# A change to a kernel

A Trainium2 kernel in raw Bass. Each change is traced through the code before it is run; then its result is given, and at the end why.

## The inputs

From the reference program:

~~~python
kernel_name = 'mk_gnn_preln_d1_gnn_r16_8da1f6'
~~~

The reference program's inputs, by name, type and shape:

~~~text
x: float32 [6250, 64]
src: int32 [206250]
dst: int32 [206250]
edge_attr_64: float32 [206250, 64]
L0_gnn_enc_node_w: float32 [64, 64]
L0_gnn_enc_node_b: float32 [64]
L0_gnn_enc_edge_w: float32 [64, 64]
L0_gnn_enc_edge_b: float32 [64]
L0_gnn_ln_g: float32 [4, 64]
L0_gnn_ln_b: float32 [4, 64]
L0_gnn_mlp1_w: float32 [4, 64, 128]
L0_gnn_mlp1_b: float32 [4, 128]
L0_gnn_mlp_ln_g: float32 [4, 128]
L0_gnn_mlp_ln_b: float32 [4, 128]
L0_gnn_mlp2_w: float32 [4, 128, 64]
L0_gnn_mlp2_b: float32 [4, 64]
L0_gnn_t: float32 [4]
~~~

## The kernel

This version passes the check below. Parts that the changes do not touch are left out, as marked.

~~~python
from contextlib import ExitStack
import numpy as np
import concourse.bass as bass
from concourse import mybir
from concourse.alu_op_type import AluOpType as ALU
FP32 = mybir.dt.float32
BF16 = mybir.dt.bfloat16
I32 = mybir.dt.int32
ACT = mybir.ActivationFunctionType
AX = mybir.AxisListType
EPS_MSG = 1e-07
LN_EPS = 1e-05
NEG = -3.0e38
RSQRT_SEED = 0x5F3759DF
OVER = (36, 21, 20, 19, 18, 18, 17, 17, 16, 16, 16, 15, 15, 15, 15, 14, 14, 14, 14, 13, 13, 13, 13,
# ... lines 16 to 21 stand in the diff
    def __init__(self, nodes, edges, layers):
        self.N, self.E, self.L = nodes, edges, layers
        self.mid = edges // 2
# ... lines 25 to 35 left out
        self.ND = -(-nodes // 128)
        self.NN = 128 * self.ND
        assert self.ND == len(OVER) == len(EDGES) == 2 * self.pairs - 1
        self.singles = 23
        self.groups = [(b, 1) for b in range(self.singles)]
# ... lines 41 to 44 left out
        self.turn = self.ND // 2
        ends = [d // 2 if d % 2 else self.ND - 1 - d // 2 for d in range(self.ND)]
        self.sorted = ends[self.turn:] + ends[:self.turn]
        self.place = [self.sorted.index(b) for b in range(self.ND)]
        self.V = [OVER[b] for b in self.sorted]
        self.K = [EDGES[b] for b in self.sorted]
        self.S = [self.G + v for v in self.V]
        self.SP = max(self.S)
# ... lines 53 to 59 left out
        self.SB = -(-(edges + 64) // 2048)
# ... lines 61 to 72 left out
        self.at = [128 * sum(self.S[:d]) for d in range(self.ND + 1)]
        self.put = self.place[-SCATTERED:]
# ... lines 75 to 83 left out
PACK_COLS = _at
CONST = {}
_at = 0
# ... lines 87 to 93 stand in the diff
KEEP_COLS = CONST["wn"][0]
class Count:
    def __init__(self, sem):
        self.sem, self.n = sem, 0
    def __call__(self, ins, by=1):
# ... lines 99 to 101 left out
class Landed:
    def __init__(self, sem):
        self.sem, self.n = sem, 0
    def __call__(self, ins):
        ins.then_inc(self.sem, 16)
        self.n += 16
        return self.sem, self.n
def scratch(nc, S, T):
    def dram(name, shape, dt=FP32):
        T[name] = nc.dram_tensor(name, shape, dt, kind="Internal").ap()
# ... lines 112 to 118 stand in the diff
    dram("enc", [2048 * S.SB, 64])
    dram("ecell", [S.at[-1] + 128 * S.K[S.put[0]], 64])
    dram("rowc", [2, S.G, 128], BF16)
    dram("ohd", [S.ND, 128, 128 * S.ones[-1]], BF16)
def build(nc, S, T):
    PE, VE, AE, GP, SP = nc.tensor, nc.vector, nc.scalar, nc.gpsimd, nc.sync
    ND, G = S.ND, S.G
    top = ExitStack()
    def sb(name, shape, dt=FP32, ctx=None):
        return (ctx or top).enter_context(nc.sbuf_tensor(name, shape, dt))
    with top:
        sems = [top.enter_context(nc.semaphore(f"m{i}")) for i in range(56)]
        assert [s.num for s in sems] == list(range(sems[0].num, sems[0].num + len(sems)))
        names = iter(sems)
        pe_s, ve_s, ae_s = (next(names) for _ in range(3))
        ld_s = [next(names) for _ in range(8)]
        st_s = [next(names) for _ in range(8)]
        pk_s, io_s, x_s, e_s, o_s = (next(names) for _ in range(5))
        gq_s = [next(names) for _ in range(16)]
# ... lines 138 to 144 left out
        def vwait(value):
            VE.wait_ge(ve_s, value)
        def awaits(engine, *tokens):
            for token in tokens:
                engine.wait_ge(*token)
        bank = [top.enter_context(nc.psum_tensor(f"bank{i}", [128, 512], FP32)) for i in range(8)]
        keep = sb("keep", [128, KEEP_COLS])
        pack = sb("pack", [128, PACK_COLS])
        kept = {n: keep[:, a:b] for n, (a, b) in CONST.items() if b <= KEEP_COLS}
        ident, iota, be, prow, base, full, iota1, we = (
# ... lines 155 to 157 left out
        zpw = sb("zpw", [128, ND, 96])
        zp = zpw[:, :, :].bitcast(BF16)
        srt = sb("srt_t", [128, ND, 4])
# ... lines 161 to 193 left out
        def straight(steps):
            while True:
                try:
                    next(steps)
                except StopIteration as e:
                    return e.value
# ... lines 200 to 234 left out
        def scalar_norm(A, src, width, centred, out):
# ... lines 236 to 267 left out
                AE.wait_ge(ae_s, q)
            for s in (0, 1):
                q = A(AE.activation(out[:, s, 0:width], src[:, s, 0:width], ACT.Identity,
# ... lines 271 to 277 stand in the diff
            es_l = [Landed(s) for s in gq_s[0:4]]
            k_enc, k_ev, ea_at, es_at = {}, {}, {}, {}
            def load(b):
                if b >= 4:
                    SP.wait_ge(pe_s, k_enc[b - 4])
                ea_at[b] = ea_l[b % 4](SP.dma_start(
                    ea[:, b % 4, :], T["ea2"][:, 1024 * b:1024 * b + 1024]))
            for b in range(3):
                load(b)
            yield
            for b in range(S.SB):
                if b + 3 < S.SB:
                    load(b + 3)
# ... lines 291 to 298 stand in the diff
                        ea[:, b % 4, 128 * q:128 * q + 128], we, start=True, stop=True)
                k_enc[b] = P(k)
                AE.wait_ge(pe_s, k_enc[b])
                if b >= 4:
                    awaits(AE, es_at[b - 4])
                for q in (0, 1):
                    k_ev[b] = A(AE.copy(es[:, b % 4, 512 * q:512 * q + 512],
                                        bank[2 * (b % 2) + q][:, :]))
                AE.wait_ge(ae_s, k_ev[b])
                es_at[b] = es_l[b % 4](AE.dma_start(
                    T["enc"][2048 * b:2048 * b + 2048, :].rearrange("(p t) f -> p (t f)", t=16),
                    es[:, b % 4, :]))
                yield
            return [es_at[b] for b in range(S.SB - 4, S.SB)]
        def prepare():
            P, V, A = fresh()
            W = S.CH + 128
            with ExitStack() as pc:
# ... lines 317 to 321 left out
                dc, sc = ints[:, 0, :], ints[:, 1, :]
                cell, run = floats[:, 0, :], floats[:, 1, :]
# ... lines 324 to 326 left out
                dup = sb("dup", [128, S.CH + 64], BF16, pc)
                same = sb("same", [128, S.CH + 64], FP32, pc)
# ... lines 329 to 335 stand in the diff
                zo = sb("zo", [128, S.pairs, 128], FP32, pc)
                sh2 = run.bitcast(I32)
                xr = zo[:, :, :].rearrange("p j c -> p (j c)")
                rest = sb("rest", [128, S.pairs, 64], FP32, pc)
                sq = sb("sq", [128, 2, 512], FP32, pc)
# ... lines 341 to 343 left out
                one = sb("one", [128, 128], FP32, pc)
                oneb = sb("oneb", [128, 128], BF16, pc)
                lowb = sb("lowb", [128, 128], BF16, pc)
                nb = sb("nb", [128, 128], FP32, pc)
                zrow = sb("zrow", [1, 160], FP32, pc)
# ... lines 349 to 361 stand in the diff
                                                            [[0, 128], [1, S.NC]])))
                got_d = d_l(SP.dma_start(dc[:, :], bass.AP(dl, 0, [[S.CH, 128], [1, W]])))
                got_s = s_l(SP.dma_start(sc[:, :], bass.AP(T["sl2"].tensor, 0,
                                                           [[S.CH, 128], [1, W]])))
                c_l(AE.dma_start(cst[:, :], T["cst"][:, KEEP_COLS:CONST_COLS]))
                got_c = c_l(AE.dma_start(keep[:, :], T["cst"][:, 0:KEEP_COLS]))
# ... lines 368 to 374 stand in the diff
                for _ in range(24):
                    PE.matmul(bank[7][:, 0:128], one[:, :], one[:, :], start=True, stop=True)
                awaits(PE, got_c, got_x)
                groups = [(g, min(4, S.pairs - g)) for g in range(0, S.pairs, 4)]
                k_q, k_v, k_p, k_m = {}, {}, {}, {}
                def variances(i):
                    g, n = groups[i]
                    PE.wait_ge(ae_s, k_q[i])
# ... lines 383 to 387 left out
                def encode(i):
                    g, n = groups[i]
                    if i >= 2:
                        PE.wait_ge(ve_s, k_m[i - 2])
                    for j in range(g, g + n):
# ... lines 393 to 419 stand in the diff
                V(VE.memset(nod[:, 2, ND:ND + 1], float(S.E)))
                awaits(VE, got_m, got_c)
# ... lines 422 to 439 left out
                def count_rows():
# ... lines 441 to 444 left out
                    for d in range(ND):
                        awaits(VE, row_at[d])
# ... lines 447 to 457 left out
                awaits(VE, got_s, got_d)
# ... lines 459 to 499 left out
                VE.wait_ge(pe_s, k_sh)
# ... lines 501 to 519 left out
                awaits(GP, v_at)
# ... lines 521 to 536 left out
                VE.wait_ge(pe_s, k_v[len(groups) - 1])
# ... lines 538 to 541 left out
                for i, (g, n) in enumerate(groups):
                    encode_to(to_nodes + i)
                    encode(i)
                    VE.wait_ge(pe_s, k_p[i])
                    k_m[i] = V(VE.tensor_tensor(
                        zs[:, g:g + n, :].rearrange("p j (s f) -> p (j s) f", s=2),
                        bank[5 + i % 2][:, 0:128 * n].rearrange("p (a f) -> p a f", f=64),
                        mu[:, 1, 2 * g:2 * g + 2 * n][:, :, None].broadcast_to([128, 2 * n, 64]),
                        ALU.mult))
                vwait(k_m[len(groups) - 1])
                k_zo = V(VE.tensor_tensor(zo[:, :, :], zs[:, :, :], nb[:, None, :].broadcast_to(
# ... lines 553 to 577 stand in the diff
                    ints[:, :, :].bitcast(FP32), floats[:, :, :]))
                k_zero = V(VE.memset(zero, 0.0))
                vwait(k_zero)
                k = V(VE.tensor_scalar(tmp[:, :], deg, 0.0, None, ALU.is_gt))
                awaits(VE, ov_at)
# ... lines 583 to 590 stand in the diff
                for i, a in enumerate(range(0, NB, 512)):
                    w = min(512, NB - a)
                    if i >= 2:
                        PE.wait_ge(ae_s, k_b[i - 2])
                        PE.wait_ge(ve_s, k_t[i - 2])
                    PE.matmul(bank[4 + i % 2][:, 0:w], lowb[:, :], flat[:, a:a + w],
                              start=True, stop=True)
                    k = P(PE.matmul(bank[6 + i % 2][:, 0:w], oneb[:, :], flat[:, a:a + w],
                                    start=True, stop=True))
                    AE.wait_ge(pe_s, k)
# ... lines 601 to 628 stand in the diff
                vwait(k)
                k = V(VE.tensor_tensor(scan, scan, total, ALU.subtract))
                vwait(k)
                VE.wait_ge(ae_s, k_b[len(k_b) - 1])
                k = V(VE.tensor_tensor(scan, scan, before, ALU.add))
# ... lines 634 to 673 stand in the diff
                                                (srt[:, :, 1], c["real"], ALU.is_lt))):
                    if k:
                        vwait(k)
                    k = V(VE.tensor_tensor(tmp[:, :], a, b, op))
                    vwait(k)
                    k = V(VE.tensor_reduce(bad[:, 1 + i:2 + i], tmp[:, :], AX.X, ALU.max))
                vwait(k)
                k = V(VE.tensor_scalar(tmp[:, 0:S.L], tin[:, :], 0.0, None, ALU.is_le))
# ... lines 682 to 695 stand in the diff
            with ExitStack() as fc:
                z = sb("z", [128, S.pairs, 128], FP32, fc)
                npd = sb("npd", [128, ND], FP32, fc)
# ... lines 699 to 705 left out
                VE.memset(h[:, :, :], 0.0).then_inc(e_s, 1)
                VE.wait_ge(e_s, 1)
                VE.sem_clear(e_s)
# ... lines 709 to 732 left out
        def lay(z, npd, wri, dci, outi, ovi, yc):
            P, V, A = fresh()
# ... lines 735 to 738 left out
            KP, MP = ([len(ds) * v[u] for u, ds in enumerate(units)] for v in (K, M))
            assert max(KP) <= 128 and max(MP) <= 128
            rpi = sb("rpi", [128, ND], I32, yc)
            cmb = sb("cmb", [128, 2, 2, 64], I32, yc)
# ... lines 743 to 746 left out
            edge = sb("edge", [128, 2, 64 * max(KP + MP)], FP32, yc)
# ... lines 748 to 756 left out
            cb = sb("cb", [128, 2, 128 * G], BF16, yc)
            row_l, cb_l = ([Landed(s) for s in ld_s[a:a + 2]] for a in (0, 2))
            oh = sb("oh_lay", [128, 128 * S.ones[-1]], BF16, yc)
# ... lines 760 to 765 left out
            pcm = sb("pcm", [128, 2, KS], I32, yc)
# ... lines 767 to 771 left out
            ptg = sb("ptg", [128, 2, KS], I32, yc)
            prows = zpw[:, :, :].rearrange("p b c -> p (b c)")[
# ... lines 774 to 781 left out
            V(VE.tensor_scalar(wri[:, :], srt[:, :, 2], float(1), None, ALU.add))
            V(VE.tensor_scalar(outi[:, :], srt[:, :, 2], float(S.front), None, ALU.add))
            k_byk = V(VE.memset(byk[:, 128 * 65:], 0.0))
            k_rph = V(VE.tensor_scalar(rph[:, :], srt[:, :, 0], float(half), None, ALU.add))
            q = V(VE.tensor_scalar(row0[:, 1:2], prow[:, 0:1], float(KS), float(S.at[-1]),
                                   ALU.mult, ALU.add))
# ... lines 788 to 796 stand in the diff
            pieces = [0, S.singles, S.singles + 8]
            def fetch(u):
                for i, d in enumerate(units[u]):
# ... lines 800 to 804 left out
                if u >= 2:
                    awaits(GP, at["cell"][u - 2])
# ... lines 807 to 815 left out
            def fill(work, to, *waits):
# ... lines 817 to 822 left out
                AE.wait_ge(pe_s, q)
# ... lines 824 to 827 left out
            def turn_codes(u):
                kk, n = K[u], M[u]
                awaits(VE, at["cmb"][u])
                for i, d in enumerate(units[u]):
# ... lines 832 to 838 left out
                    if u:
                        VE.wait_ge(pe_s, k["turned"])
# ... lines 841 to 854 left out
            def turn_edges(u):
                awaits(PE, at["edge"][u])
                rows = edge[:, u % 2, 0:64 * KP[u]].rearrange("p (k f) -> p k f", f=64)
# ... lines 858 to 866 left out
            def spread(u):
# ... lines 868 to 871 left out
                def slots(i):
# ... lines 873 to 875 left out
                    if g >= 3:
                        VE.wait_ge(pe_s, k["put"][g - 3])
# ... lines 878 to 928 left out
            def rows(d, own):
                n = n_rows[0]
                n_rows[0] += 1
                r = n % 2
                if n >= 2:
                    VE.wait_ge(pe_s, k["turn"][n - 2])
                q = V(VE.tensor_tensor(lcf[:, r, :], own[:, 0:G], base, ALU.subtract))
                k["split", d] = V(VE.tensor_copy(ovi[:, S.voff[d]:S.voff[d + 1]],
                                                 own[:, G:S.S[d]]))
                PE.wait_ge(ve_s, q)
                if n >= 2:
                    PE.wait_ge(ae_s, k["row"][n - 2])
                k["turn"][n] = P(PE.transpose(bank[r][0:G, 0:128], lcf[:, r, :], ident))
                AE.wait_ge(pe_s, k["turn"][n])
                if n >= 2:
                    awaits(AE, at["row"][n - 2])
                k["row"][n] = A(AE.copy(rowt[0:G, r, :], bank[r][0:G, 0:128]))
                SP.wait_ge(ae_s, k["row"][n])
                if n >= 2:
                    awaits(SP, at["cb"][n - 2])
                    SP.wait_ge(ve_s, k["eq"][n - 2])
                at["row"][n] = row_l[r](SP.dma_start(T["rowc"][r], rowt[0:G, r, :]))
                awaits(SP, at["row"][n])
                at["cb"][n] = cb_l[r](SP.dma_start(cb[:, r, :], T["rowc"][r:r + 1].rearrange(
                    "o s i -> o (s i)").broadcast_to([128, 128 * G])))
                return n, d
            def compares(n, d):
                awaits(VE, at["cb"][n])
                for eight in eights:
# ... lines 958 to 960 left out
                    if eight[0] == pieces[part] and part in at["oh"]:
                        awaits(VE, at["oh"][part])
                    to = oh[:, 128 * S.ones[eight[0]]:128 * S.ones[eight[-1] + 1]]
                    if wide == 1:
                        q = V(VE.tensor_scalar(to, wave, prow[:, 0:1], None, ALU.is_equal))
                    else:
                        to = to.rearrange("p (a t i) -> p a t i", t=2, i=128)
# ... lines 968 to 992 left out
            def fetch_half(j, h):
                if j:
                    awaits(GP, at["sc"][j - 1, h])
# ... lines 996 to 999 left out
            def fetch_slots(j):
                d = S.put[j]
                u, i = S.where[d]
                if j >= 2:
                    GP.wait_ge(ve_s, k["ptg"][j - 2])
# ... lines 1005 to 1010 left out
            def targets(j):
                d, r = S.put[j], j % 2
                if j >= 2:
                    vwait(k["pick"][j - 2])
                    awaits(VE, at["sc"][j - 2, 1])
# ... lines 1016 to 1019 left out
                awaits(VE, at["pcm"][j])
# ... lines 1021 to 1028 left out
                vwait(max(q3, q))
                V(VE.tensor_scalar(psr[:, r, :], psl[:, 1, :], 1.0, None, ALU.add))
                q = V(VE.tensor_tensor(pto[:, :], pto[:, :], pval[:, :], ALU.mult))
# ... lines 1032 to 1038 stand in the diff
                targets(0)
# ... lines 1040 to 1045 stand in the diff
                            awaits(GP, at["prows"][j, h])
                            GP.wait_ge(ve_s, k["ptg"][j])
                        a = 64 * (e % half)
                        at["sc"][j, h] = sc_l[h](GP.indirect_dma_start(
                            T["ecell"], bass.IndirectOffsetOnAxis(ap=ptg[:, j % 2, e:e + 1],
                                                                  axis=0),
                            prows[:, h, a:a + 64], None))
                        if e == 5 and j:
                            fetch_half(j, 1)
                        if e == half + 5 and j + 1 < SCATTERED:
                            fetch_half(j + 1, 0)
                            targets(j + 1)
                        yield
            def pick(j):
                d, r = S.put[j], j % 2
                vwait(k["ptg"][j])
                if j:
                    vwait(k["split", S.put[j - 1]])
# ... lines 1064 to 1079 left out
            def two_to_one(many, few):
                done = object()
                while True:
                    left = [next(steps, done) for steps in (many, many, few)].count(done)
# ... lines 1084 to 1106 left out
            for u in range(len(units)):
# ... lines 1108 to 1121 left out
                put = n_put < SCATTERED and n_put in k["ptg"]
# ... lines 1123 to 1130 left out
            awaits(SP, *(at["cell"][u] for u in (last - 1, last)), *at["oh"].values(), at["z"],
# ... lines 1132 to 1134 left out
        def layer(number, args, counts, landed, link):
# ... lines 1136 to 1140 left out
            P, V, A = counts
# ... lines 1142 to 1144 left out
            both, NA, NB = bank[5], bank[6][:, 0:256], bank[6][:, 256:512]
# ... lines 1146 to 1180 left out
            def load_oh(d):
                if d % 2 in link["oh_free"]:
                    SP.wait_ge(pe_s, link["oh_free"][d % 2])
# ... lines 1184 to 1192 left out
            def passes(d, j):
                if j == 0:
                    awaits(PE, at["oh"][d])
                if d == 0:
                    awaits(PE, got_z[j])
# ... lines 1198 to 1212 left out
            def add(d, j):
                if j == 0:
                    awaits(VE, at["x"][d])
                VE.wait_ge(pe_s, k["pass"][d, j])
# ... lines 1217 to 1220 left out
                k["add"][d] = V(VE.tensor_tensor(
                    half(t, q, q + hi - lo), by_slot(gps[j % n_gp][:, 0:64 * (hi - lo)]),
                    by_slot(x_of(d, lo, hi)), ALU.add))
# ... lines 1224 to 1226 left out
            def over(d):
                awaits(VE, at["g"][d])
                row = gb[:, 64 * S.gb_at[d]:64 * (S.gb_at[d] + S.V[d])]
# ... lines 1230 to 1238 left out
            def most(d):
# ... lines 1240 to 1251 left out
                if u >= 2:
                    AE.wait_ge(ve_s, k["node", "den"][u - 2])
# ... lines 1254 to 1260 left out
            def sub(d, i):
# ... lines 1262 to 1264 left out
                if n >= EP_SLICES:
                    VE.wait_ge(pe_s, k["sums"][ring_user[n - EP_SLICES]])
# ... lines 1267 to 1275 left out
            def mul(d, i):
# ... lines 1277 to 1285 left out
                rows = ep[:, r, :, :].rearrange("p s f -> p (s f)")
# ... lines 1287 to 1293 left out
            def fold(d):
                u, i = S.where[d]
                VE.wait_ge(pe_s, k["sums"][d, len(slices(d)) - 1])
                if u >= 2:
                    vwait(k["node", "den"][u - 2])
# ... lines 1299 to 1304 left out
            def node_unit(u):
# ... lines 1306 to 1311 left out
                if u - 1 in k["node", "z"]:
                    VE.wait_ge(ae_s, k["node", "z"][u - 1])
# ... lines 1314 to 1317 left out
                k["node", "den"][u] = q_num = V(VE.scalar_tensor_tensor(
                    na[:, 2, :, :], D, EPS_MSG, Q, ALU.mult, ALU.add))
# ... lines 1320 to 1330 left out
                AE.wait_ge(pe_s, q)
# ... lines 1332 to 1336 left out
                AE.wait_ge(pe_s, q)
# ... lines 1338 to 1343 left out
                AE.wait_ge(pe_s, q)
# ... lines 1345 to 1353 left out
                VE.wait_ge(pe_s, q)
# ... lines 1355 to 1366 left out
                if u % 2 in link["rows"]:
                    awaits(VE, link["rows"][u % 2])
                vwait(q)
                to = zb[:, r, :, 0:64]
                y = na[:, 0, :, :]
                if final:
                    awaits(VE, at["xg"][blocks[-1]])
# ... lines 1374 to 1387 left out
                left = zb[:, r, :, 0:64]
                parts = zb[:, r, :, 64:160].bitcast(BF16)
                for part in range(3):
                    to = parts[:, :, 64 * part:64 * part + 64]
                    AE.wait_ge(ve_s, q)
                    q = A(AE.copy(to, left))
                    if part < 2:
# ... lines 1395 to 1397 left out
                        left = zr[:, part, :, :]
                k["node", "rows"][u] = q
            def store_rows(u):
                GP.wait_ge(ae_s, k["node", "rows"][u])
# ... lines 1402 to 1522 left out
        def general_layers(gs):
# ... lines 1524 to 1534 left out
            we, wn, bn, cen, ms = (gcst[:, slice(*CONST[n])] for n in ("we", "wn", "bn", "cen",
# ... lines 1536 to 1545 left out
            P, V, A = fresh()
            with ExitStack() as pc:
                srct = sb("srct", [128, 2 * NT], I32, pc)
                f1 = sb("f1", [128, 2 * NT], FP32, pc)
                sq = sb("gsq", [128, 512], FP32, pc)
                xr = sb("gxr", [128, 512], FP32, pc)
# ... lines 1552 to 1554 left out
                zo = sb("gzo", [128, 4, 128], FP32, pc)
                xt = h[:, :, :].rearrange("p j c -> p (j c)")
# ... lines 1557 to 1561 left out
                SP.dma_start(srct[:, :], T["src_t"]).then_inc(ld_s[0], 16)
# ... lines 1563 to 1575 left out
                SP.dma_start(xt[0:64, :], T["xt"][:, bass.ds(first_row, NP)]).then_inc(x_s, 16)
# ... lines 1577 to 1580 left out
                VE.wait_ge(ld_s[0], 16)
# ... lines 1582 to 1587 left out
                for e in (PE, VE):
                    e.wait_ge(ld_s[1], 16)
# ... lines 1590 to 1592 left out
                for g in range(0, S.pairs, 4):
# ... lines 1594 to 1598 left out
                    AE.wait_ge(pe_s, k)
# ... lines 1600 to 1607 left out
                    VE.wait_ge(pe_s, k)
# ... lines 1609 to 1625 left out
                    for s in (0, 1):
                        lo = s * NP + 128 * g
                        SP.dma_start(tbl[lo:lo + w, :].rearrange("(q p) f -> p q f", p=128),
                                     zo[:, 0:n, 64 * s:64 * s + 64]).then_inc(io_s, 16)
# ... lines 1630 to 1638 left out
            def node_pair(j, cnt, row0, n_io):
                P, V, A = cnt
                cols = slice(128 * j, 128 * j + 128)
                if "left" in nodes:
                    PE.wait_ge(ve_s, nodes["left"])
                for s in (0, 1):
                    k_t = P(PE.transpose(NA[:, 128 * s:128 * s + 128], acc2[:, s, cols], ident))
                AE.wait_ge(pe_s, k_t)
# ... lines 1647 to 1668 left out
                AE.wait_ge(pe_s, q)
# ... lines 1670 to 1674 left out
                VE.wait_ge(pe_s, k_w1)
# ... lines 1676 to 1683 left out
                AE.wait_ge(pe_s, q)
# ... lines 1685 to 1692 left out
                VE.wait_ge(pe_s, k_w2)
# ... lines 1694 to 1719 left out
            def general():
                with ExitStack() as gc:
# ... lines 1722 to 1733 left out
                    def per_edge(body, chained):
                        with VE.Fori(0, 128) as e:
                            d = VE.value_load(dn[0:1, bass.ds(e, 1)], min_val=0, max_val=2 * NP)
                            body(d, e).then_inc(e_s, 1)
                            if chained:
                                VE.wait_ge(e_s, 1)
                                VE.sem_clear(e_s)
                    def one_tile(sweep, s, t):
                        P, V, A = fresh()
                        lo = 64 * s
                        SP.dma_start(ea[lo:lo + 64, :], T["ea"][lo:lo + 64, bass.ds(t * 128, 128)]
                                     ).then_inc(ld_s[0], 16)
                        SP.dma_start(di[:, :], T["dlin"][0:1, bass.ds(
                            t * 128 + (1 + 128 * S.b_tile * s), 128)]).then_inc(ld_s[1], 16)
                        k = V(VE.tensor_copy(ic[:, :], idx[:, bass.ds(t * 2 + s, 1)]))
                        GP.wait_ge(ve_s, k)
                        GP.indirect_dma_start(ge[:, :], None, tbl, bass.IndirectOffsetOnAxis(
                            ap=ic[:, 0:1], axis=0)).then_inc(ga_s[0], 16)
                        VE.wait_ge(ld_s[1], 16)
# ... lines 1753 to 1763 left out
                        PE.wait_ge(ld_s[0], 16)
# ... lines 1765 to 1769 left out
                        AE.wait_ge(pe_s, k)
# ... lines 1771 to 1774 left out
                        VE.wait_ge(pe_s, k)
# ... lines 1776 to 1784 left out
                        VE.wait_ge(pe_s, k)
                        V(VE.tensor_copy(rr[:, :], NA[:, 0:128]))
                        per_edge(lambda d, e: VE.tensor_copy(col(rm, e), col(top_m, d)), False)
                        VE.wait_ge(e_s, 128)
# ... lines 1789 to 1792 left out
                        VE.sem_clear(e_s)
# ... lines 1794 to 1805 left out
            ov = h[:, :, :].rearrange("p j (s f) -> p j s f", s=2)
            def put_out(V, parts):
                vwait(V.n)
                for a, b in parts:
                    VE.tensor_tensor(h[:, a:b, :], xs[:, a:b, :, :].rearrange(
                        "p j s f -> p j (s f)"), z[:, a:b, :], ALU.add).then_inc(e_s, 1)
                    SP.wait_ge(e_s, 1 + out_parts.index((a, b)))
# ... lines 1813 to 1822 left out
            with nc.Fori(0, S.L) as number:
# ... lines 1824 to 1827 left out
                P, V, A = fresh()
# ... lines 1829 to 1849 left out
def lay_out(S, a):
# ... lines 1851 to 1882 left out
    def rows(v, times=1):
        v = np.asarray(v, f32)
        return np.broadcast_to(np.concatenate([v] * times), (128, times * v.size))
# ... lines 1886 to 1893 left out
    node = part + 128 * np.arange(S.ND, dtype=f32)[None]
    wrap = np.zeros((128, 128), f32)
    wrap[0, 127] = 1
    fields = {
        "ident": np.eye(128, dtype=f32), "iota": rows(np.arange(128)),
        "be": rows(p["enc_edge_b"], 2), "prow": part + 128 * np.arange(2, dtype=f32),
        "base": rows([128 * b + 1 for b, _ in S.groups]), "full": rows(S.S),
        "we": diagonal(p["enc_edge_w"]), "wn": diagonal(p["enc_node_w"]),
        "bn": rows(p["enc_node_b"], 2),
# ... lines 1903 to 1909 stand in the diff
    pack = np.stack([np.concatenate([
        diagonal(p["mlp1_w"][i]), p["mlp2_w"][i], rows(p["mlp1_b"][i], 2),
        rows(p["mlp2_b"][i], 2), rows(p["ln_g"][(i + 1) % S.L], 2),
        rows(p["ln_b"][(i + 1) % S.L], 2), p["mlp_ln_g"][i][:, None],
        p["mlp_ln_b"][i][:, None], np.broadcast_to(p["t"][i], (128, 1)),
# ... lines 1915 to 1926 left out
    S = Shapes(a["x"].shape[0], a["src"].shape[0], a["L0_gnn_t"].shape[0])
    laid = lay_out(S, a)
    nc = bacc.Bacc("TRN2", target_bir_lowering=False, num_devices=1)
    T = {k: nc.dram_tensor("in_" + k, list(v.shape), mybir.dt.from_np(v.dtype),
                           kind="ExternalInput").ap() for k, v in laid.items()}
# ... lines 1932 to 1936 left out
~~~

## The check

Each version is built for the chip and then run in the instruction-level simulator with its race detector on. The run must end, and the outputs must be finite and agree with the reference within bounds. A version can fail by a data race, a semaphore race, a deadlock, NaN or inf, wrong values, a read of memory that it has not written, or a refusal by the build. The simulator fills memory that was never written with NaN and refuses most reads of bytes that still belong to an earlier tile.

## Change 1, to the kernel above

~~~diff
--- before.py
+++ after.py
@@ -16,6 +16,8 @@
         12, 12, 12, 12, 12, 11, 11, 11, 11, 11, 10, 10, 10, 10, 9, 9, 9, 9, 8, 8, 8, 7, 7, 6, 6, 5)
 EDGES = (64,) + (54,) * 2 + (52,) * 2 + (50,) * 4 + (48,) * 8 + (46,) * 8 + (44,) * 10 + (42,) * 14
 SCATTERED = 14
+BINS, SORT = 40, 7
+assert max(OVER) < BINS - 1
 EP_SLICES, EP_SLOTS = 3, 28
 RING, GB_BLOCKS = 60, 6
 class Shapes:
@@ -87,7 +89,7 @@
 for _n, _w in (("ident", 128), ("iota", 128), ("be", 128), ("prow", 2),
                ("base", 36), ("full", 49), ("iota1", 128), ("we", 128), ("wn", 128), ("bn", 128), ("cen", 128),
                ("ms", 2), ("lower", 128), ("shift", 128), ("wrap", 128), ("node", 49),
-               ("bins", 64), ("most_v", 49), ("most_k", 49), ("real", 49)):
+               ("bins", BINS), ("at", 49), ("most_v", 49), ("most_k", 49), ("real", 49)):
     CONST[_n] = (_at, _at + _w)
     _at += _w
 CONST_COLS = _at
@@ -112,7 +114,6 @@
     dram("tbl", [2 * S.RP, 64])
     dram("slotd", [128 * S.CH, 1], I32)
     dram("ovd", [128 * S.CH, 1])
-    dram("srt", [S.NN, 4])
     dram("zraw", [S.NN, 64])
     for i in (0, 1):
         dram(f"ztab{i}", [S.RT, 160])
@@ -271,7 +272,7 @@
                                     bias=0.0 if centred else shift[:, s:s + 1],
                                     scale=root[:, s:s + 1]))
             return q
-        def encode_edges(P, A, ctx, begin):
+        def encode_edges(P, A, ctx):
             ea = sb("ea_in", [128, 4, 1024], FP32, ctx)
             es = sb("es_out", [128, 4, 1024], FP32, ctx)
             ea_l = [Landed(s) for s in st_s[0:4]]
@@ -291,8 +292,6 @@
                 awaits(PE, ea_at[b])
                 if b >= 2:
                     PE.wait_ge(ae_s, k_ev[b - 2])
-                else:
-                    awaits(PE, *begin())
                 for q in range(8):
                     k = PE.matmul(
                         bank[2 * (b % 2) + q // 4][:, 128 * (q % 4):128 * (q % 4) + 128],
@@ -329,7 +328,6 @@
                 smp = sb("smp", [128, S.NC], I32, pc)
                 rw = sb("rw", [128, 4, 576], I32, pc)
                 junk = sb("junk", [128, 3, 576], BF16, pc)
-                clr = sb("clr", [128, 64 * S.S[S.put[0]]], FP32, pc)
                 tin = sb("tin", [128, S.L], FP32, pc)
                 xt = sb("xt", [128, S.NP], FP32, pc)
                 zs = sb("zs", [128, S.pairs, 128], FP32, pc)
@@ -349,13 +347,17 @@
                 nod = sb("nod", [128, 8, ND + 1], FP32, pc)
                 ni = sb("ni", [128, 3, ND], I32, pc)
                 node4 = sb("node4", [128, ND, 4], FP32, pc)
+                onr = rw[:, :, :].rearrange("p a b -> p (a b)")[:, 0:256 * SORT].bitcast(
+                    FP32).rearrange("p (r d n) -> p r d n", r=2, n=128)
+                onq = sb("onq", [128, SORT, ND], FP32, pc)
+                vals = sb("vals", [128, 2, SORT, 4 * ND], FP32, pc)
                 bad = sb("bad", [128, 8], FP32, pc)
                 tot = sb("tot", [128, 2], FP32, pc)
                 tmp = sb("tmp", [128, ND], FP32, pc)
                 ext = sb("ext", [128, 1], FP32, pc)
-                d_l, m_l, s_l, c_l, x_l, t_l, r_l = (Landed(s) for s in ld_s[0:7])
+                d_l, m_l, s_l, c_l, x_l, t_l = (Landed(s) for s in ld_s[0:6])
                 rw_l = [Landed(s) for s in gq_s[4:8]]
-                ov_l, srt_l = Landed(gq_s[10]), Landed(gq_s[11])
+                ov_l = Landed(gq_s[10])
                 z_l, w_l = Landed(st_s[5]), Landed(st_s[6])
                 dl = T["dl2"].tensor
                 got_m = m_l(SP.dma_start(smp[:, :], bass.AP(T["smp"].tensor, 0,
@@ -368,7 +370,6 @@
                 got_x = x_l(AE.dma_start(xt[:, :], T["xt2"]))
                 got_t = t_l(AE.dma_start(tin[:, :], bass.AP(T["t"].tensor, 0,
                                                             [[0, 128], [1, S.L]])))
-                GP.memset(clr[:, :], 0.0).then_inc(e_s, 1)
                 k_one = V(VE.memset(one[:, :], 1.0))
                 V(VE.memset(zrow[:, :], 0.0))
                 PE.wait_ge(ve_s, k_one)
@@ -393,27 +394,28 @@
                         k_p[i] = P(PE.matmul(
                             bank[5 + i % 2][:, 128 * (j - g):128 * (j - g) + 128],
                             xr[:, 128 * j:128 * j + 128], c["wn"], start=True, stop=True))
+                encoding = encode_edges(P, A, pc)
+                begun = [0]
+                def encode_to(step):
+                    while begun[0] <= step:
+                        next(encoding)
+                        begun[0] += 1
                 for i, (g, n) in enumerate(groups):
+                    encode_to(2 * i)
                     c0, w = 128 * g, 128 * n
                     if i >= 2:
                         PE.wait_ge(ae_s, k_q[i - 2])
-                    k = P(PE.matmul(bank[i % 2][:, 0:w], c["cen"], xt[:, c0:c0 + w],
+                    k = P(PE.matmul(bank[5 + i % 2][:, 0:w], c["cen"], xt[:, c0:c0 + w],
                                     start=True, stop=True))
                     if i:
                         variances(i - 1)
                     AE.wait_ge(pe_s, k)
                     if i >= 2:
                         AE.wait_ge(pe_s, k_v[i - 2])
-                    A(AE.activation(sq[:, i % 2, 0:w], bank[i % 2][:, 0:w], ACT.Square))
-                    k_q[i] = A(AE.activation(xr[:, c0:c0 + w], bank[i % 2][:, 0:w], ACT.Relu))
+                    A(AE.activation(sq[:, i % 2, 0:w], bank[5 + i % 2][:, 0:w], ACT.Square))
+                    k_q[i] = A(AE.activation(xr[:, c0:c0 + w], bank[5 + i % 2][:, 0:w], ACT.Relu))
                 variances(len(groups) - 1)
-                encoding = encode_edges(P, A, pc, lambda: [(ae_s, k_q[len(groups) - 1])])
-                begun = [0]
-                def encode_to(step):
-                    while begun[0] <= step:
-                        next(encoding)
-                        begun[0] += 1
-                to_counts, to_nodes, to_ranks = (S.SB * q // 100 for q in (54, 62, 88))
+                to_counts, to_nodes, to_ranks = (S.SB * q // 100 for q in (60, 68, 90))
                 encode_to(to_counts)
                 nodes = c["node"]
                 cf, rl, rp, rend, deg, ov, rank = (nod[:, i, 0:ND] for i in range(7))
@@ -553,25 +555,24 @@
                     [128, S.pairs, 128]), ALU.add))
                 k_zz = V(VE.tensor_tensor(zs[:, :, :], zs[:, :, :], c["bn"][:, None, :]
                                           .broadcast_to([128, S.pairs, 128]), ALU.add))
-                vwait(k_zo)
+                k = k_zo
                 for j0, s in ((0, 0), (1, 1)):
                     n, at = S.pairs - j0, S.pairs * s
                     left = zo[:, j0:S.pairs, 64 * s:64 * s + 64]
                     for part in range(3):
                         to = zp[:, at:at + n, 64 * part:64 * part + 64]
-                        k = V(VE.tensor_copy(to, left))
-                        vwait(k)
+                        AE.wait_ge(ve_s, k)
+                        k_zpw = A(AE.copy(to, left))
                         if part < 2:
+                            VE.wait_ge(ae_s, k_zpw)
                             k = V(VE.tensor_tensor(rest[:, 0:n, :], left, to, ALU.subtract))
                             left = rest[:, 0:n, :]
-                            vwait(k)
-                k_zpw = k
                 vwait(k_deg)
                 V(VE.tensor_copy(oneb[:, :], one[:, :]))
                 V(VE.tensor_copy(lowb[:, :], c["lower"]))
-                NB = 64 * ND
+                NB = BINS * ND
                 flat = key[:, :, :].rearrange("p a b -> p (a b)")[:, 0:NB]
-                ohr = flat.rearrange("p (b d) -> p b d", b=64)
+                ohr = flat.rearrange("p (b d) -> p b d", b=BINS)
                 zero = eq[:, :, :].rearrange("p a b -> p (a b)")[:, 0:NB]
                 before = xt[:, 0:NB]
                 total, scan = (t.rearrange("p a w -> p (a w)")[:, 0:NB] for t in (
@@ -583,8 +584,11 @@
                 vwait(k)
                 k = V(VE.tensor_tensor(ov, ov, tmp[:, :], ALU.mult))
                 vwait(k)
-                k = V(VE.tensor_tensor(ohr, c["bins"][:, :, None].broadcast_to(
-                    [128, 64, ND]), ov[:, None, :].broadcast_to([128, 64, ND]), ALU.is_equal))
+                k = V(VE.tensor_scalar(tmp[:, :], ov, float(BINS - 1), None, ALU.min))
+                vwait(k)
+                k = V(VE.tensor_tensor(
+                    ohr, c["bins"][:, :, None].broadcast_to([128, BINS, ND]),
+                    tmp[:, None, :].broadcast_to([128, BINS, ND]), ALU.is_equal))
                 encode_to(to_ranks)
                 PE.wait_ge(ve_s, k)
                 k_b, k_t = {}, {}
@@ -601,28 +605,22 @@
                     k_b[i] = A(AE.copy(before[:, a:a + w], bank[4 + i % 2][:, 0:w]))
                     VE.wait_ge(pe_s, k)
                     k_t[i] = V(VE.tensor_copy(total[:, a:a + w], bank[6 + i % 2][:, 0:w]))
-                encoded = straight(encoding)
                 SP.wait_ge(ve_s, k_slot)
                 w_at = w_l(SP.dma_start(T["slotd"].rearrange("(p c) o -> p (c o)", p=128),
                                         sh[:, 0:S.CH]))
+                encode_to(begun[0])
                 SP.wait_ge(ve_s, k_zz)
                 for j0, s in ((0, 0), (1, 1)):
                     lo, hi = (0, S.NP) if s == 0 else (S.NP, S.NN)
-                    for tab, o, t in ((T["ztab0"][:, 0:64], 1, zo), (T["ztab1"][:, 0:64], 1, zo),
-                                      (T["zraw"], 0, zs)):
+                    for tab, o, t in ((T["zraw"], 0, zs), (T["ztab0"][:, 0:64], 1, zo)):
                         z_l(SP.dma_start(tab[lo + o:hi + o, :].rearrange("(j p) f -> p j f", p=128),
                                          t[:, j0:S.pairs, 64 * s:64 * s + 64]))
+                        encode_to(begun[0])
                 for i in (0, 1):
                     z_l(SP.dma_start(T[f"ztab{i}"][0:1, :], zrow[:, :]))
-                SP.wait_ge(ve_s, k_zpw)
-                for i in (0, 1):
-                    z_at = z_l(SP.dma_start(T[f"ztab{i}"][1:1 + S.NN, 64:160].rearrange(
-                        "(b p) c -> p b c", p=128), zpw[:, :, :]))
-                zero_l = Landed(st_s[4])
-                SP.wait_ge(e_s, 1)
-                for d in S.put:
-                    c_at = zero_l(SP.dma_start(T["ecell"][S.at[d]:S.at[d + 1], :].rearrange(
-                        "(p s) f -> p (s f)", p=128), clr[:, 0:64 * S.S[d]]))
+                SP.wait_ge(ae_s, k_zpw)
+                z_at = z_l(SP.dma_start(T["ztab0"][1:1 + S.NN, 64:160].rearrange(
+                    "(b p) c -> p b c", p=128), zpw[:, :, :]))
                 vwait(V.n)
                 k = V(VE.tensor_tensor_scan(scan, total, zero, 0.0,
                                             ALU.add, ALU.add))
@@ -634,40 +632,48 @@
                 vwait(k)
                 k = V(VE.tensor_tensor(scan, scan, flat, ALU.mult))
                 vwait(k)
-                k = V(VE.tensor_reduce(rank, scan.rearrange("p (b d) -> p d b", b=64),
+                k = V(VE.tensor_reduce(rank, scan.rearrange("p (b d) -> p d b", b=BINS),
                                        AX.X, ALU.add))
                 vwait(k)
-                q = V(VE.tensor_copy(ni[:, 0, :], rank))
-                vwait(k)
-                k_back = V(VE.tensor_scalar(rl, rank, 128.0 * (ND // 2) - 0.5, None, ALU.is_gt))
-                vwait(q)
-                k = V(VE.tensor_scalar(ni[:, 1, :], ni[:, 0, :], 7, None, ALU.logical_shift_right))
-                vwait(k)
-                k = V(VE.tensor_scalar(cf, ni[:, 1, :], -512.0, 128.0 * (2 * ND - 3), ALU.mult,
-                                       ALU.add))
-                q = V(VE.scalar_tensor_tensor(tmp[:, :], ni[:, 1, :], 128.0, rank, ALU.mult,
-                                              ALU.add))
-                vwait(max(k, k_back))
-                k = V(VE.tensor_tensor(cf, cf, rl, ALU.mult))
-                vwait(max(k, q))
-                k = V(VE.scalar_tensor_tensor(tmp[:, :], tmp[:, :], 128.0, cf, ALU.add, ALU.add))
-                vwait(k)
-                k = V(VE.tensor_scalar(cf, tmp[:, :], 128.0 * S.turn - 0.5, -128.0 * ND,
-                                       ALU.is_gt, ALU.mult))
-                vwait(k)
-                V(VE.scalar_tensor_tensor(ni[:, 2, :], tmp[:, :], 128.0 * (ND - S.turn), cf,
-                                          ALU.add, ALU.add))
+                k = V(VE.tensor_copy(ni[:, 0, :], rank))
                 for i, v in enumerate((rp, deg, nodes, ov)):
-                    k = V(VE.tensor_copy(node4[:, :, i], v))
-                GP.wait_ge(ve_s, k)
-                for d in range(ND):
-                    srt_at = srt_l(GP.indirect_dma_start(
-                        T["srt"], bass.IndirectOffsetOnAxis(ap=ni[:, 2, d:d + 1], axis=0),
-                        node4[:, d, :], None))
-                awaits(AE, srt_at)
-                got_r = r_l(AE.dma_start(srt[:, :, :], T["srt"].rearrange("(d p) c -> p d c",
-                                                                          p=128)))
-                awaits(VE, got_r, got_t)
+                    V(VE.tensor_copy(node4[:, :, i], v))
+                vwait(k)
+                V(VE.tensor_scalar(ni[:, 1, :], ni[:, 0, :], 127, None, ALU.bitwise_and))
+                k = V(VE.tensor_scalar(ni[:, 2, :], ni[:, 0, :], 7, None, ALU.logical_shift_right))
+                vwait(k)
+                V(VE.tensor_copy(rl, ni[:, 1, :]))
+                k = V(VE.tensor_copy(cf, ni[:, 2, :]))
+                k_val, k_put = {}, {}
+                for i, a in enumerate(range(0, ND, SORT)):
+                    n, r = min(SORT, ND - a), i % 2
+                    if i >= 2:
+                        VE.wait_ge(pe_s, k_put[i - 2])
+                    vwait(k)
+                    V(VE.tensor_tensor(
+                        onr[:, r, 0:n, :], iota[:, None, :].broadcast_to([128, n, 128]),
+                        rl[:, a:a + n][:, :, None].broadcast_to([128, n, 128]), ALU.is_equal))
+                    k = V(VE.tensor_tensor(
+                        onq[:, 0:n, :], c["at"][:, None, :].broadcast_to([128, n, ND]),
+                        cf[:, a:a + n][:, :, None].broadcast_to([128, n, ND]), ALU.is_equal))
+                    vwait(k)
+                    k = k_val[i] = V(VE.tensor_tensor(
+                        vals[:, r, 0:n, :].rearrange("p d (q c) -> p d q c", c=4),
+                        onq[:, 0:n, :, None].broadcast_to([128, n, ND, 4]),
+                        node4[:, a:a + n, None, :].broadcast_to([128, n, ND, 4]), ALU.mult))
+                    PE.wait_ge(ve_s, k)
+                    for d in range(n):
+                        k_put[i] = P(PE.matmul(bank[4][:, 0:4 * ND], onr[:, r, d, :],
+                                               vals[:, r, d, :], start=(a + d == 0),
+                                               stop=(a + d == ND - 1)))
+                    if begun[0] < S.SB:
+                        encode_to(begun[0])
+                encoded = straight(encoding)
+                VE.wait_ge(pe_s, k_put[len(k_put) - 1])
+                k_srt = V(VE.tensor_copy(srt[:, :, :], bank[4][:, 0:4 * ND].rearrange(
+                    "p (q c) -> p q c", c=4)))
+                vwait(k_srt)
+                awaits(VE, got_t)
                 k = None
                 for i, (a, b, op) in enumerate(((srt[:, :, 3], c["most_v"], ALU.is_gt),
                                                 (srt[:, :, 1], c["most_k"], ALU.is_gt),
@@ -682,14 +688,14 @@
                 vwait(k)
                 k = V(VE.tensor_reduce(bad[:, 4:5], tmp[:, 0:S.L], AX.X, ALU.max))
                 PE.wait_ge(ve_s, k)
-                k = P(PE.matmul(bank[4][:, 0:5], one[:, :], bad[:, 0:5], start=True, stop=True))
+                k = P(PE.matmul(bank[5][:, 0:5], one[:, :], bad[:, 0:5], start=True, stop=True))
                 VE.wait_ge(pe_s, k)
-                k = V(VE.tensor_reduce(tot[:, 0:1], bank[4][:, 0:5], AX.X, ALU.add))
+                k = V(VE.tensor_reduce(tot[:, 0:1], bank[5][:, 0:5], AX.X, ALU.add))
                 vwait(k)
                 k = V(VE.tensor_scalar(tot[:, 1:2], tot[:, 0:1], 0.0, None, ALU.is_equal))
                 vwait(k)
                 k_fast = V(VE.tensor_copy(flag[:, :], tot[:, 1:2]))
-                awaits(SP, z_at, w_at, c_at, *encoded)
+                awaits(SP, z_at, w_at, *encoded)
                 for e in (PE, VE, AE, GP, SP):
                     e.wait_ge(ve_s, k_fast)
         def sorted_path():
@@ -788,9 +794,13 @@
             vwait(q)
             k_waste = V(VE.tensor_scalar(waste[:, :], iota[:, 0:KS], row0[:, 1:2], None, ALU.add))
             k_z = V(VE.memset(z[:, 0, 64:128], 0.0))
+            few = PACK_COLS // 64
+            none = pack[:, 0:64 * few]
+            k_none = V(VE.memset(none, 0.0))
+            none_l = [Landed(s) for s in st_s[6:8]]
             k = {n: {} for n in ("kc", "kct", "ev", "hot", "spread", "put", "code", "turn", "row",
                                  "eq", "split", "ptg", "pick")}
-            at = {n: {} for n in ("cmb", "edge", "cell", "oh", "pcm", "prows", "sc", "row", "cb")}
+            at = {n: {} for n in ("cmb", "edge", "cell", "oh", "pcm", "prows", "sc", "row", "cb", "none")}
             n_fill, n_hot, n_rows = [0], [0], [0]
             eights = [list(range(a, min(a + 8, S.singles))) for a in range(0, S.singles, 8)]
             eights += [list(range(a, min(a + 8, G))) for a in range(S.singles, G, 8)]
@@ -1032,7 +1042,17 @@
                 vwait(q)
                 k["ptg"][j] = V(VE.tensor_tensor(ptg[:, r, :], pto[:, :], waste[:, :], ALU.add))
                 vwait(k["ptg"][j])
+            def empty(j):
+                d = S.put[j]
+                cells = T["ecell"][S.at[d]:S.at[d + 1], :].rearrange("(p s) f -> p (s f)", p=128)
+                for a in range(0, S.S[d], few):
+                    b = min(a + few, S.S[d])
+                    at["none"][j] = none_l[j % 2](SP.dma_start(cells[:, 64 * a:64 * b],
+                                                               none[:, 0:64 * (b - a)]))
             def scattering():
+                SP.wait_ge(ve_s, k_none)
+                for j in (0, 1):
+                    empty(j)
                 fetch_slots(0)
                 fetch_half(0, 0)
                 fetch_half(0, 1)
@@ -1040,6 +1060,9 @@
                 for j in range(SCATTERED):
                     if j + 1 < SCATTERED:
                         fetch_slots(j + 1)
+                    awaits(GP, at["none"][j])
+                    if j and j + 1 < SCATTERED:
+                        empty(j + 1)
                     for e in range(KS):
                         h = e // half
                         if e % half == 0:
@@ -1903,7 +1926,7 @@
         "cen": diagonal(np.eye(64, dtype=f32) - f32(1 / 64)),
         "ms": diagonal(np.full((64, 1), 1 / 64, f32)),
         "lower": np.triu(np.ones((128, 128), f32), 1), "shift": np.eye(128, k=-1, dtype=f32),
-        "wrap": wrap, "node": node, "bins": rows(63 - np.arange(64)), "most_v": rows(S.V),
+        "wrap": wrap, "node": node, "bins": rows(BINS - 1 - np.arange(BINS)), "at": rows(S.sorted), "most_v": rows(S.V),
         "most_k": rows([min(k, 63) for k in S.K]), "real": (part + 128 * np.array(S.sorted, dtype=f32) < N).astype(f32),
         "iota1": rows(np.arange(128) + 1)}
     cst = np.concatenate([fields[n] for n in CONST], 1)
~~~

### Trace

1. Hunks in order.
   - `BINS, SORT = 40, 7`; `bins` goes from 64 to 40 columns and `at` (49) is new. DRAM `srt` goes.
   - `encode_edges` loses `begin` (banks 0-3).
   - `clr`, its `e_s` increment, `r_l`, `srt_l` and `zero_l` go. `onr` (over `rw`), `onq` and `vals` come.
   - Centring moves from banks 0/1 to 5/6, with edge encoding interleaved.
   - The bf16 split into `zp` moves to ScalarE.
   - Ranking uses 40 clipped bins. `ztab1` loses its bulk fill.
   - The sort by indirect DMA becomes 49 matmuls into bank 4; the flag sum moves to bank 5.
   - `lay` zeroes `ecell` from `pack`, on `st_s[6:8]`.
   - The host supplies the new constants.

2. Banks. Does edge encoding meet another user of banks 0-3? It writes `bank[2 * (b % 2) + q // 4]`. Centring has left banks 0/1, so the `begin` token has nothing to protect. Encoding needs `we` in `keep`, and `awaits(PE, got_c, got_x)` precedes it. Centring reuses bank 5+i%2 after `PE.wait_ge(ae_s, k_q[i - 2])`. The later `encode(0)` and `encode(1)` write 5 and 6 without a VectorE wait, but `variances(len(groups) - 1)` has made PE wait for the last `k_q`, which follows every ACT read there. The bank of `variances` is left out. Its results are read after much edge encoding in the old code, which excludes 0-3; bank 5 or 6 would already have needed a wait before `encode(0)` that is not printed. Nothing printed shows a clash.

3. Generator length. `encoding` yields once after the loads and once per b, so SB+1 times. The groups loop has 7 trips (25 pairs in fours), calling `encode_to` up to 12. At `to_ranks`, `begun` is floor(0.9 SB)+1; one call and six in the store loops add 7. That stays within SB+1 if SB - floor(0.9 SB) is at least 7, so SB of about 61 or more. 49 blocks of 128 nodes with degree caps of 42 to 64 and overflow caps near 13 over 36 groups suggest about 200,000 edges, SB about 98: 89+7=96, below 99. The sort loop guards with `begun[0] < S.SB` and `straight` finishes the rest. No fault at that size.

4. ScalarE split. Can `rest` be overwritten while ACT reads it? Part 0: ACT waits for `k_zo` and copies; VectorE waits for `k_zpw` and writes `rest`. Part 1: ACT waits for that and reads; VectorE waits again before the in-place subtract. Part 2: ACT waits and reads. In the second half, VectorE's first write waits for a later ACT count than that read. The store waits on `ae_s, k_zpw`. The removed `vwait(k_zo)` guarded only this block. The bf16 destinations are in SBUF, which is legal for ACT. Closed.

5. Bins. NB = 40*49 = 1960, pieces 512, 512, 512, 424. `tmp` is min(ov, 39), and `bins` runs 39 down to 0, so every node has exactly one bin. Overflows of 39 or more exceed `max(OVER)` = 36 and are rejected through the unclipped `ov` in `node4`. Before writing `tmp` again, VectorE waits for the multiplication that read it. Ranks stay 0..6271.

6. Placement. The old arithmetic gave front rank block b the position 2b+1, then rotated by `turn`. `ends` assigns d//2 to odd d, the same map. `at` = `S.sorted`, so `at[q] == rank >> 7` picks that q, and `rank & 127` picks the partition. Both integer operations are VectorE on I32, with `vwait(k)` after the copy to `ni[:, 0, :]`.

7. Sort operands. `rw` holds 2304 words and `onr` takes 1792, as [2, 7, 128]. The visible consumer of the row loads is `awaits(VE, row_at[d])`; the reads themselves are left out. `vals` has three free dimensions (7, 49, 4). The Trainium skill, in the DVE page on scalar operands, gives the three-pattern tensor_tensor layout 3-D patterns; partitions are counted separately per the SBUF page, so it fits. The stationary operand is 128x128 and the moving one 196 columns, inside one bank.

8. Sort loop.
   - i=0: `vwait(k)` covers `rl`, `cf` and the earlier `node4` copies. `onr` then `onq` are written, waited, then `vals`. PE waits for `vals` and issues 7 matmuls, the first with start.
   - i=2: `VE.wait_ge(pe_s, k_put[0])` frees slot 0.
   - i=3: the same with `k_put[1]` and slot 1; `onq` is rewritten only after the preceding `vals` operation is waited.
   - i=6: a=42, n=7, a+d reaches 48 and stop is set.
   - Interleaved encodings clear bits only in banks 0-3, so the PSUM page's warning about a second `first_mm` in one bank does not apply. Bank 4's earlier ACT reader is ordered through VectorE's wait on the last `k_b`. Each output has one nonzero term. Row starts are carried by a factor 1.0.
   - `srt` is copied after the last `k_put`, then `vwait(k_srt)`. Bank 5's ACT and VectorE reads are behind PE's wait as well.

9. Space in `prepare`. `S.put[0]` is the place of block 35, with OVER 10, so S=46 and `clr` was 46*256 = 11776 bytes. `onq` is 1372 and `vals` 10976. Constants add 25 columns, 100 bytes. Net growth is 672 bytes; the total cannot be formed.

10. `e_s` and tables. The GpSimd increment and SP's wait leave together. `sorted_path` increments `e_s` itself before its wait. Does anything read `ztab1` unfilled? Row 0 is still zeroed, and the row scatter index `srt[:, :, 2] + 1` spans all NN nodes. The choice of table per layer is left out; two alternating tables with the first full is consistent.

11. Zeroing in `lay`. SP waits for `k_none` before reading `pack`. `awaits(GP, at["none"][j])` precedes every scatter of block j, so zeroes land before data. Block widths are cut by `few`, with matching slices on both sides. When `pack` gets its first weights is left out, as is any other user of `st_s[6:8]`. `w_l` used `st_s[6]` earlier, but `row_l` likewise restarts `ld_s[0:2]` from zero here, so a clear between phases is implied by printed lines.

12. Can `empty(2)` meet GP's wait for `none[0]`? Both use `none_l[0]`, and the DMA page warns about DMAs in flight sharing a semaphore. SP has no direct wait. `empty(2)` is emitted KS scatter steps after GP's wait for `none[0]`. In between comes the main work: GP fetches, `awaits(VE, at["cmb"][u])`, then `rows` with VectorE to PE to ACT and `SP.wait_ge(ae_s, k["row"][n])`. A fetch issued after GP's wait orders SP behind it. Whether each j has such a fetch, the last ones included, stands in omitted lines. This stays open; no printed line makes it a failure.

13. Weighing. The sort, split and banks close. The riskiest new access is the `none_l` reuse (possible semaphore race), then `pack` as zero source; for block data, `awaits(GP, at["none"][j])` closes the order. A pass is forecast, with that semaphore as the main doubt.

Verdict before the run: it passes the check (chance of passing: 74 in 100).

### Result

The version failed with a semaphore race.

~~~text
SemaphoreRace: SP (I-4497) increments semaphore 117:m17 from 64 to 80 and is not ordered after Pool (I-3678)'s wait for it >= 64, which can be met by SP (I-3636) (incremented it to 16), SP (I-3637) (incremented it to 32), SP (I-3638) (incremented it to 48), SP (I-3639) (incremented it to 64) and also by SP (I-3637) (incremented it to 32), SP (I-3638) (incremented it to 48), SP (I-3639) (incremented it to 64) and this update: on hardware the wait may pass after either.
~~~

## Trying a fix

Step 12 found this: `m17` is `st_s[6]`, `none_l[0]`; I-3636 to I-3639 are `empty(0)`, I-3678 is Pool's wait, and I-4497 opens `empty(2)`. SP needs `at["none"][j - 1]` before reusing either parity's semaphore, so new increments follow the counted ones without depending on Pool.

~~~diff
--- before.py
+++ after.py
@@ -1063,4 +1063,5 @@
                     awaits(GP, at["none"][j])
                     if j and j + 1 < SCATTERED:
+                        awaits(SP, at["none"][j - 1])
                         empty(j + 1)
                     for e in range(KS):
~~~

Blocks j-1 and j+1 share a semaphore, and SP now waits for every earlier increment on it before adding one. The wait depends only on DMAs that SP has already issued, whose source is ready, so it adds no deadlock and no space. What remains is what the race hid: `pack` may be loaded in left-out lines while zeroes are read, or the flags or sort may give wrong values. Those doubts weigh less than the direct cure. Chance of passing: 83 in 100.

The patched version passed the check.

The run confirms the missing order on SP; the patched version was not run on a chip. The patch cures the fault: the next block's zeroing on a semaphore starts only after the increments counted there have landed. SP waits once, before the first DMA of that block; the block's own DMAs need no wait among themselves, because Pool waits only for the count of the last. The alternating zeroing stays, but SP can no longer run ahead of block j-1's zeroes. The same wait, on `at["none"][j - 2]` for j of 2 or more, could stand inside `empty`.

## Why change 1 failed

An increment that a `>=` wait did not count is safe if ordered after that wait or after the increments it counted. It races when it is ordered after neither and can fill the count in place of a counted one, as the first increment of `empty(2)` could. The Trainium skill's DMA page gives the reason: DMAs in flight sharing one semaphore can fill each other's count. Before the change, `c_at` held the final count of `zero_l`, so SP's wait counted every zeroing DMA.

On a chip, an early pass would let scatters into block 0 race its zeroing, which could erase rows. Whether SP ever arrives that early is not run.

The trace in hindsight. Step 12 went wrong. It found that "SP has no direct wait", then leaned on "A fetch issued after GP's wait orders SP behind it", and left the point open. Such a fetch helps only if SP waits, before it issues `empty(2)`, on something that depends on it. The printed order counts against the nearest candidate: `fetch_slots(j + 1)` stands before `awaits(GP, at["none"][j])`, so `pcm[1]`, if the left-out lines of that call load it, and `targets(1)`, which awaits it, prove nothing about that wait. The step also ended on "no printed line makes it a failure", which is the wrong test: the order has to be shown, and the printed lines gave neither order in full. A wait on SP for its own earlier DMAs would have been enough.

Step 11 also closed too soon: "so zeroes land before data" needs the count that Pool waits for to come only from the DMAs it counts, for block 0 its own four, which is exactly what fails. Step 13 repeated that closure.

Two recounts hold: 672 bytes of growth and S=46 for block 35. Step 3 miscounted the store loops: two trips over two tables make four `encode_to` calls, not six, so five are added after `to_ranks`, not seven. At SB=98 that gives 94, below 99, and the bound needs SB - floor(0.9 SB) of at least 5, so its conclusion of no fault at that size stands. The `pack` question named second is untouched by the patch, and the patched version gives no failure from it.

To carry over. When a semaphore is incremented beyond a count that some wait needs, trace a chain to the queue that issues the new increment, either from that wait or from the increments which it counts. A fetch issued before the wait cannot carry the order from it.
